# A change to a kernel

A Trainium2 kernel in raw Bass. Each change is traced through the code before it is run; then its result is given, and at the end why.

## The inputs

The reference program's inputs, by name, type and shape:

~~~text
x: float32 [8, 256, 128]
ctx_1024: float32 [8, 256, 128]
g_xattn: float32 [2]
g_ffn: float32 [2]
L0_xattn_Wq: float32 [128, 128]
L0_xattn_bq: float32 [128]
L0_xattn_Wk: float32 [128, 128]
L0_xattn_bk: float32 [128]
L0_xattn_Wv: float32 [128, 128]
L0_xattn_bv: float32 [128]
L0_xattn_Wo: float32 [128, 128]
L0_xattn_bo: float32 [128]
L0_ffn_integration_weight: float32 [128]
L0_ffn_mu: float32 [128]
L0_ffn_router_w1: float32 [128, 32]
L0_ffn_router_b1: float32 [32]
L0_ffn_router_w2: float32 [32, 8]
L0_ffn_router_b2: float32 [8]
L0_ffn_halt_w1: float32 [128, 32]
L0_ffn_halt_b1: float32 [32]
L0_ffn_halt_w2: float32 [32, 1]
L0_ffn_halt_b2: float32 [1]
L0_ffn_expert_w1: float32 [8, 256, 64]
L0_ffn_expert_b1: float32 [8, 64]
L0_ffn_expert_w2: float32 [8, 64, 384]
L0_ffn_expert_b2: float32 [8, 384]
L0_ffn_shared_w1: float32 [256, 64]
L0_ffn_shared_b1: float32 [64]
L0_ffn_shared_w2: float32 [64, 384]
L0_ffn_shared_b2: float32 [384]
L0_ffn_shared_weight: float32 []
L0_ffn_refine_w1: float32 [128, 256]
L0_ffn_refine_b1: float32 [256]
L0_ffn_refine_w2: float32 [256, 128]
L0_ffn_refine_b2: float32 [128]
L1_ffn_Wr: float32 [128, 8]
L1_ffn_br: float32 [8]
L1_ffn_W1: float32 [8, 128, 512]
L1_ffn_b1: float32 [8, 512]
L1_ffn_W2: float32 [8, 128, 512]
L1_ffn_b2: float32 [8, 512]
L1_ffn_W3: float32 [8, 512, 128]
L1_ffn_b3: float32 [8, 128]
~~~

## The kernel

This version passes the check below. Parts that the changes do not touch are left out, as marked.

~~~python
import math
from contextlib import ExitStack
import concourse.bass as bass
from concourse import mybir
F32 = mybir.dt.float32
F32R = mybir.dt.float32r
BF16 = mybir.dt.bfloat16
U32 = mybir.dt.uint32
U16 = mybir.dt.uint16
I32 = mybir.dt.int32
F8 = mybir.dt.float8e4
ALU = mybir.AluOpType
ACT = mybir.ActivationFunctionType
AX = mybir.AxisListType
B, S, D = 8, 256, 128
T = B * S
P = 128
NT = T // P
CH = 512
NC = T // CH
TC = CH // P
BC = CH // S
# ... lines 23 to 45 left out
W_BUFS, X_BUFS = 4, 12
# ... lines 47 to 50 left out
L = NC - 1
# ... lines 52 to 54 left out
        self.engine, self.semaphore, self.n = engine, semaphore, 0
    def then(self, instruction):
        instruction.then_inc(self.semaphore, 1)
        self.n += 1
    def wait(self):
        self.engine.wait_ge(self.semaphore, self.n)
def flamingo(nc, a, out):
    ctx = ExitStack()
    with ctx:
# ... lines 64 to 68 left out
        xn = sb("xn", [P, NT, D])
        xT = sb("xT", [P, T])
        ident = sb("ident", [P, P])
# ... lines 72 to 77 left out
        tg = sb("tg", [P, 4])
# ... lines 79 to 98 left out
        fw1 = sb("fw1", [P, 2 * D])
        fb1 = sb("fb1", [P, 2])
        fw2 = sb("fw2", [P, 2, D])
# ... lines 102 to 109 left out
        ctxT = sa("ctxT", [P, T])
# ... lines 111 to 120 left out
        qs = sa("qs", [P, PAIRS, T], BF16)
        ks = sa("ks", [P, PAIRS, T], BF16)
        v_all = xT[:].rearrange("p (t h d) -> p t h d", h=H, d=HD)
        v_aug = sa("v_aug", [P, BC, 2, H, 32])
# ... lines 125 to 133 left out
        stage_b = ExitStack()
        def sm(name, shape, dt=F32):
            return stage_b.enter_context(nc.sbuf_tensor(name, shape, dt))
# ... lines 137 to 142 stand in the diff
        weight = sm("weight", [P, 2, NC, CH])
        sig_g = sm("sig_g", [P, 3, CH])
        sig_a = sm("sig_a", [P, 3, CH])
# ... lines 146 to 149 left out
        w2t = sm("w2t", [P, 2, CH])
        logits = sm("logits", [P, NT, E])
        top = sm("top", [P, NT, E])
        top_at = sm("top_at", [P, NT, E], U32)
        top_atf = sm("top_atf", [P, NT, 2])
        gap = sm("gap", [P, NT])
        exp_gap = sm("exp_gap", [P, NT])
        shares1 = sm("shares1", [P, NT, 2])
        router_h = w1t[:, 0, :]
        route = w1t[:, 1:3, :].rearrange("p a n -> p (a n)").bitcast(BF16).rearrange("p (t n) -> p t n", n=P)
        stage_b.close()
# ... lines 161 to 168 stand in the diff
        iota8 = sc("iota8", [P, E])
        route_f = sc("route_f", [P, 16 * E + E * E + 2 * BLOCKS])
        thr = route_f[:, 0:16 * E].rearrange("p (e i) -> p e i", i=16)
        tri8 = route_f[:, 16 * E:16 * E + E * E].rearrange("p (e i) -> p e i", i=E)
        jcol = route_f[:, 16 * E + E * E:16 * E + E * E + BLOCKS]
        jrow = route_f[:, 16 * E + E * E + BLOCKS:16 * E + E * E + 2 * BLOCKS]
        route_b = sc("route_b", [P, 2 * P], BF16)
# ... lines 176 to 182 stand in the diff
        sums2 = sc("sums2", [P, B, 2])
        logits2 = sc("logits2", [P, NT, E])
        top2 = sc("top2", [P, NT, E])
        top2_at = sc("top2_at", [P, NT, E], U32)
        top2_atf = sc("top2_atf", [P, NT, 2])
        is_top = sc("is_top", [P, NT, 2, E], BF16)
        fresh = sc("fresh", [P, E])
        place = sc("place", [P, GR, E])
        slot_f = sc("slot_f", [P, NT * 2])
        slot = sc("slot", [P, NT * 2], U32)
# ... lines 193 to 206 left out
        late_table = sc("late_table", [P, LATE, 2], I32)
        gap2 = sc("gap2", [P, NT])
        w_top = sc("w_top", [P, NT, 2])
# ... lines 210 to 218 stand in the diff
        back = sc("back", [P, NT, 2, D])
        stage_c.close()
        stacked = nc.dram_tensor("stacked", [2, D, 6, T], BF16).ap()
        sorted_x = nc.dram_tensor("sorted_x", [SLOTS, ROW], F32).ap()
        sorted_y = nc.dram_tensor("sorted_y", [2 * T + SLOTS, D], F32).ap()
        psum = ctx.enter_context(nc.psum_tensor("psum", [P, 8, CH], F32))
        bank = [psum[:, i, :] for i in range(8)]
# ... lines 226 to 243 left out
        xn_ready = sem("xn_ready")
        xT_psum = sem("xT_psum")
        xT_ready = sem("xT_ready")
# ... lines 247 to 286 left out
        gelu_done = sem("gelu_done")
        masked_first = sem("masked_first")
        masked_second = sem("masked_second")
# ... lines 290 to 292 left out
        soft_done = sem("soft_done")
        gate_psum = sem("gate_psum")
        sigmoid_done = sem("sigmoid_done")
        state_ready = sem("state_ready")
        refine_psum = sem("refine_psum")
        refine_h_ready = sem("refine_h_ready")
        refined_psum = sem("refined_psum")
        x2_ready = sem("x2_ready")
# ... lines 301 to 344 left out
        fb2_ready = sem("fb2_ready")
# ... lines 346 to 349 left out
        def chunk(c):
            return slice(c * CH, (c + 1) * CH)
        ROUTE_AT = (5, 7)
        RANK_AT = NT * E
# ... lines 354 to 357 left out
        for c in range(NC):
            routing += [("routeT", c, 0)] + [("chosen", c, i) for i in range(8)] + [("weight", c, k) for k in range(2)]
# ... lines 360 to 365 left out
        def last_read(name, c, i=0):
# ... lines 367 to 375 left out
                return routeT_ready, d + 1
            if was == "weight":
                return weight_ready, 2 * d + j + 1
# ... lines 379 to 384 stand in the diff
        def _(sp):
            xv = a["x"].rearrange("(t p) f -> p t f", p=P)
            sp.dma_start(x[:, 0:TC, :], xv[:, 0:TC, :]).then_inc(x_in[0], 16)
            for dst, src in ((ident, a["ident"]), (wqT, a["wqT"]), (wkT, a["wkT"]), (wvT, a["wvT"])):
# ... lines 389 to 392 left out
            for dst, src in ((rw1, "rw1"), (rw2, "rw2"), (rb1, "rb1"), (ew1, "ew1"), (eb1, "eb1"), (ew2, "ew2"), (eb2, "eb2"),
                             (choice_rows, "choice_rows"), (sw1, "sw1"), (sb1, "sb1"), (sw2, "sw2"), (sb2, "sb2"), (hw2, "hw2"),
                             (mu, "mu"), (iota24, "iota24"), (fw1, "fw1"), (fb1, "fb1"), (fw2, "fw2")):
# ... lines 396 to 403 left out
            def stack_out(c):
                sp.wait_ge(parts_ready, c + 1)
                pc = parts[:, c]
                for s, r0, r1, lo in ((0, 0, 3, 0), (0, 3, 4, 2), (0, 4, 6, 1)):
                    sp.dma_start(stacked[s, :, r0:r1, chunk(c)], pc[:, s, lo:lo + r1 - r0, :]).then_inc(stacked_out[c], 16)
                for r0, r1, part in ((0, 3, 2), (3, 5, 1), (5, 6, 0)):
                    sp.dma_start(stacked[1, :, r0:r1, chunk(c)],
                                 pc[:, 1, part:part + 1, :].to_broadcast([P, r1 - r0, CH])).then_inc(stacked_out[c], 16)
            def stack_in(c):
                sp.wait_ge(stacked_out[c], 96)
                for h in range(2):
                    rows = slice(64 * h, 64 * h + ROWS)
                    view = stacked.rearrange("s (p a d) r n -> s a (d r) p n", a=2, d=HD)
                    sp.dma_start(qs[rows, :, chunk(c)], view[0, h, :, :, chunk(c)]).then_inc(stacks_in[c], 16)
                    sp.dma_start(ks[rows, :, chunk(c)], view[1, h, :, :, chunk(c)]).then_inc(stacks_in[c], 16)
# ... lines 419 to 440 left out
                place_maxima(b, 0)
                place_maxima(b, 1)
# ... lines 443 to 453 stand in the diff
                sp.dma_start(dst, src, allow_slow_non_contiguous=True).then_inc(small2_in, 16)
            def entry(j, field, most):
# ... lines 456 to 504 left out
        def _(pool):
# ... lines 506 to 526 left out
            def add_output_bias():
                pool.wait_ge(bo_gated, 1)
                pool.wait_ge(parts_ready, NC)
                for c in range(NC):
                    pool.wait_ge(xn_ready, c + 1)
                    xc = x[:, c * TC:(c + 1) * TC, :]
                    nc.gpsimd.tensor_tensor(xc, xc, bo[:].rearrange("p (o f) -> p o f", o=1).to_broadcast([P, TC, D]), ALU.add).then_inc(xb_ready, 1)
            def scale_weights():
# ... lines 535 to 540 left out
                for i in range(3):
                    part = eb2_parts[:, 0, :]
# ... lines 543 to 559 left out
                nc.gpsimd.tensor_tensor(fb2[:], fb2[:], iw[:], ALU.mult).then_inc(fb2_ready, 1)
            for b in range(B):
                if b % BC == 0:
                    pool.wait_ge(v_ready, b // BC + 1)
                if b >= BC:
                    pool.wait_ge(pv_done, GROUPS * (b - BC + 1))
# ... lines 566 to 580 left out
            for c in range(NC):
                pool.wait_ge(chosen_ready, 8 + 4 * c)
                pool.wait_ge(chosen_odd_ready, 4 * c)
                for j in range(4):
                    pool.wait_ge(masked_first, 4 * c + j + 1)
                    h1 = hidden[:, 1, j, c, :]
                    nc.gpsimd.tensor_tensor(h1, h1, chosen[:, 1, j, c, :], ALU.mult).then_inc(masked_second, 1)
            for c in range(NC):
                pool.wait_ge(xn_ready, NC + c + 1)
                pool.wait_ge(xT_psum, NC + c + 1)
                pool.wait_ge(fb2_ready, 1)
                xc = xn[:, c * TC:(c + 1) * TC, :]
                steps.then(nc.gpsimd.tensor_tensor(xc, xc, fb2[:].rearrange("p (o f) -> p o f", o=1).to_broadcast([P, TC, D]), ALU.add))
            for c in range(NC):
                n = NC + c
                for j in range(4):
                    e = 4 * n + j
                    pool.wait_ge(gelu_done, 5 * n + j + 1)
                    nc.gpsimd.tensor_tensor(hidden[:, 1, j, c, :], unmasked[:, e % 2, :], chosen[:, 1, j, c, :], ALU.mult).then_inc(masked_second, 1)
            rstd_of(2)
            def send_rows(c, groups):
# ... lines 602 to 604 left out
                pool.wait_ge(xn_ready, 3 * NC + c + 1)
# ... lines 606 to 625 left out
        def _(act):
# ... lines 627 to 630 left out
            nc.scalar.activation(tg[:], gates[:], ACT.Tanh).then_inc(tg_ready, 1)
            for c in range(NC):
                act.wait_ge(xT_psum, c + 1)
                nc.scalar.copy(xT[:, chunk(c)], bank[4 * (c % 2)][:]).then_inc(xT_ready, 1)
                act.wait_ge(qkv_psum, c + 1)
                for s in range(2):
# ... lines 637 to 639 left out
                    nc.scalar.activation(qk[:, s, :], ps[:], ACT.Identity, bias=qk_bias[:, s:s + 1]).then_inc(qk_high, 1)
                    nc.scalar.activation(parts[:, c, s, 2, :], ps[:], ACT.Identity, bias=qk_bias[:, s:s + 1]).then_inc(qk_high, 1)
            def copy_columns(c):
                act.wait_ge(xT_psum, NC + c + 1)
                act.wait_ge(v_aug_ready, 4 * (c + 1))
                nc.scalar.copy(xT[:, chunk(c)], bank[min(c, 2)][:]).then_inc(xT_ready, 1)
            for n, (what, b, h) in enumerate(slots):
                act.wait_ge(s2_ready, n + 1)
                if what == "max":
                    if b:
                        act.wait_ge(max_rows_in[h], 64 * b)
                    nc.scalar.copy(maxT[:, h, :], s2[n % 2].bitcast(BF16)[0:16, 0:S]).then_inc(exp_done, 1)
# ... lines 652 to 661 left out
            def first_gelu(c, j):
                m = 5 * c + j
                act.wait_ge(hidden_psum, m + 1)
                if j < 4:
                    nc.scalar.activation(hidden[:, 1, j, c, :], bank[m % 2][:], ACT.Gelu, bias=eb1[:, j:j + 1]).then_inc(gelu_done, 1)
                else:
                    nc.scalar.activation(shared_h[:, c, :], bank[m % 2][0:96, :], ACT.Gelu, bias=sb1[:, 0:1]).then_inc(gelu_done, 1)
            def router_gelu(rows, n):
                act.wait_ge(router_psum, n)
                nc.scalar.activation(router_h[rows, :], bank[3][rows, :], ACT.Gelu, bias=rb1[rows, 0:1]).then_inc(router_h_ready, 1)
            def copy_route(c):
                act.wait_ge(routeT_psum, c + 1)
                nc.scalar.copy(routeT[:, c, :], routing_bank("routeT", c).bitcast(BF16)[:, 0:CH]).then_inc(routeT_ready, 1)
            def keep_choice(c, i):
                act.wait_ge(chosen_psum, 8 * c + i + 1)
                nc.scalar.activation(chosen[:, i // 4, i % 4, c, :], routing_bank("chosen", c, i), ACT.Copy, saturate=False).then_inc(chosen_ready, 1)
            def keep_weights(c):
                for k in range(2):
                    act.wait_ge(weight_psum, 2 * c + k + 1)
                    nc.scalar.copy(weight[:, k, c, :], routing_bank("weight", c, k)).then_inc(weight_ready, 1)
# ... lines 682 to 686 left out
            copy_columns(L)
            first_gelu(1, 2)
            router_gelu(slice(32 * L, P), NC)
# ... lines 690 to 699 left out
            def gelus(c):
                n = NC + c
                for j in range(4):
                    e = 4 * n + j
                    act.wait_ge(hidden_psum, 5 * n + j + 1)
                    act.wait_ge(masked_first, e - 1)
                    act.wait_ge(masked_second, e - 1)
                    nc.scalar.activation(unmasked[:, e % 2, :], bank[(5 * n + j) % 2][:], ACT.Gelu, bias=eb1[:, j:j + 1]).then_inc(gelu_done, 1)
                act.wait_ge(hidden_psum, 5 * n + 5)
                nc.scalar.activation(shared_h[:, c, :], bank[(5 * n + 4) % 2][0:96, :], ACT.Gelu, bias=sb1[:, 0:1]).then_inc(gelu_done, 1)
            def softplus(it, c):
                for k in range(3):
# ... lines 712 to 716 left out
                    nc.scalar.activation(t, t, ACT.Ln, bias=1.0).then_inc(ln_done, 1)
            def sigmoids(it, c):
                n = NC * it + c
                if n:
                    act.wait_ge(state_ready, n)
                outs = [(halt, hb2[:, 0:1])] + [(sig_g[:, k, :], sb2[:, 2:3] if k == 0 else 0.0) for k in range(3)]
                if it:
                    outs += [(sig_a[:, k, :], sb2[:, 0:1] if k == 0 else 0.0) for k in range(3)]
                for i, (dst, bias) in enumerate(outs):
# ... lines 726 to 731 stand in the diff
                        gelus(c)
# ... lines 733 to 748 stand in the diff
                tc = slice(c * TC, (c + 1) * TC)
                nc.scalar.copy(xp[:, tc, 1, 0:D], xp[:, tc, 0, 0:D]).then_inc(second_rows, 1)
            def second_weights(c):
                act.wait_ge(gap2_ready, c + 1)
# ... lines 753 to 758 stand in the diff
                    second_weights(ROUTE_AT.index(b - 1))
                if b < B:
                    act.wait_ge(negmax2_ready, b + 1)
                    if b >= 2:
                        act.wait_ge(probsT_psum, b - 1)
                    for q in range(2):
                        last = nc.scalar.activation(probs2[:, b % 2, q, :], bank[b % 2][:, q * S:(q + 1) * S], ACT.Exp,
                                                    bias=negmax2[:, b, q:q + 1], accum_out=sums2[:, b, q:q + 1])
                    last.then_inc(exp2_done, 1)
                if b > 0:
# ... lines 769 to 771 left out
                    nc.scalar.copy(probsT[:, (b - 1) % 2, :, :].rearrange("p k q -> p (k q)"), bank[2 + (b - 1) % 2][:]).then_inc(probsT_ready, 1)
# ... lines 773 to 775 left out
            def copy_rowsT(j):
# ... lines 777 to 779 left out
                nc.scalar.copy(xbT[:, j % 2, :], bank[6 + j % 2][:, 0:P]).then_inc(xbT_ready, 1)
            copy_rowsT(0)
            copy_rowsT(1)
            for j in range(BLOCKS):
# ... lines 784 to 786 left out
                for m in range(MT):
                    nc.scalar.activation(silu_g[:, j % 2, m, :], bank[j % 2][:, m * P:(m + 1) * P], ACT.Silu,
                                         bias=wb[:, j % W_BUFS, B1_AT + m:B1_AT + m + 1]).then_inc(silu_done, 1)
                if j + 2 < BLOCKS:
                    copy_rowsT(j + 2)
            for c in range(NC):
                act.wait_ge(shareT_psum, c + 1)
                nc.scalar.copy(shareT[:, c, :], bank[6 + c % 2][0:E, :]).then_inc(shareT_ready, 1)
        @block.vector
        def _(dve):
            steps = Chain(dve, dve_step)
            def layer_norm_stats(c):
                for t in range(c * TC, (c + 1) * TC):
                    steps.then(nc.vector.bn_stats(stats[:, t, :], x[:, t, :]))
                steps.wait()
                for t in range(c * TC, (c + 1) * TC):
                    last = nc.vector.bn_aggr(meanvar[:, t, :], stats[:, t, :])
                last.then_inc(stats_ready, 1)
            def layer_norm_apply(c, n):
                dve.wait_ge(rstd_ready, n)
                for t in range(c * TC, (c + 1) * TC):
                    last = nc.vector.tensor_scalar(xn[:, t, :], x[:, t, :], meanvar[:, t, 0:1], rstd[:, t:t + 1],
                                                   ALU.subtract, ALU.mult)
                last.then_inc(xn_ready, 1)
            def layer_norm_rows(c):
# ... lines 812 to 815 left out
                last.then_inc(xn_ready, 1)
# ... lines 817 to 826 left out
            nc.vector.tensor_scalar(bo[:], bo[:], tg[:, 0:1], None, ALU.mult).then_inc(bo_gated, 1)
            for c in range(NC):
                dve.wait_ge(qkv_psum, c + 1)
                vb = bank[4 * (c % 2) + 3][:].rearrange("p (t f) -> p t f", f=D)
                nc.vector.tensor_tensor(v_all[:, c * TC:(c + 1) * TC].rearrange("p t h d -> p t (h d)"), vb,
                                        bv[:].rearrange("p (o f) -> p o f", o=1).to_broadcast([P, TC, D]), ALU.add).then_inc(v_ready, 1)
# ... lines 833 to 871 left out
            def residual(b):
                dve.wait_ge(y_psum, b + 1)
                if b % BC == 0:
                    dve.wait_ge(xb_ready, b // BC + 1)
                xb = x[:, 2 * b:2 * b + 2, :].rearrange("p t f -> p (t f)")
                nc.vector.scalar_tensor_tensor(xb, o[b % 2][:, 0:2 * D], tg[:, 0:1], xb, ALU.mult, ALU.add).then_inc(x1_ready, 1)
# ... lines 878 to 900 left out
            def choose_experts(c):
                tc = slice(c * TC, (c + 1) * TC)
                dve.wait_ge(logits_psum, c + 1)
                nc.vector.tensor_tensor(logits[:, tc, :], routing_bank("logits", c)[:, 0:TC * E].rearrange("p (t e) -> p t e", e=E),
                                        rb2[:].rearrange("p (o e) -> p o e", o=1).to_broadcast([P, TC, E]), ALU.add).then_inc(logits_read, 1)
# ... lines 906 to 919 left out
            def weigh_choices(c):
# ... lines 921 to 931 left out
                for r in range(3):
                    part = route[:, tc, 64 + r:P:32]
# ... lines 934 to 960 left out
            def mask_first(it, c):
# ... lines 962 to 964 left out
                for j in range(4):
                    e = 4 * (NC * it + c) + j
                    dve.wait_ge(gelu_done, 5 * (NC * it + c) + j + 1)
                    src = unmasked[:, e % 2, :] if it else hidden[:, 1, j, c, :]
                    nc.vector.tensor_tensor(hidden[:, 0, j, c, :], src, chosen[:, 0, j, c, :], ALU.mult).then_inc(masked_first, 1)
            def keep_odd_choices(c):
                for i in range(1, 8, 2):
                    dve.wait_ge(chosen_psum, 8 * c + i + 1)
                    nc.vector.tensor_copy(chosen[:, i // 4, i % 4, c, :], routing_bank("chosen", c, i), saturate=False).then_inc(chosen_odd_ready, 1)
# ... lines 974 to 977 left out
            def softplus(it, c):
                def capped(k):
                    u = 3 * (NC * it + c) + k
                    dve.wait_ge(soft_psum, u + 1)
                    nc.vector.tensor_scalar(soft[:, k, c % 2, :], bank[2 + u % 3][:], sb2[:, 1:2] if k == 0 else 0.0, CAP,
                                            ALU.add, ALU.min).then_inc(capped_ready, 1)
                def uncapped(k):
# ... lines 985 to 987 left out
                    nc.vector.scalar_tensor_tensor(t, bank[2 + u % 3][:], sb2[:, 1:2] if k == 0 else 0.0, t, ALU.add, ALU.max).then_inc(soft_done, 1)
# ... lines 989 to 994 left out
            def scale_first(c):
                s = [soft[:, k, c % 2, :] for k in range(3)]
                dve.wait_ge(soft_done, 3 * c + 3)
# ... lines 998 to 1001 left out
            def first_step(c):
                s = [soft[:, k, c % 2, :] for k in range(3)]
                t = [w1t[:, k, :] for k in range(3)]
                xc, vc, u = xT[:, chunk(c)], v[:, c, :], w2t[:, 0, :]
                dve.wait_ge(sigmoid_done, gate_use(0, c) + 1)
                steps.wait()
                steps.then(nc.vector.scalar_tensor_tensor(u, xc, mu[:, 0:1], halt[:], ALU.subtract, ALU.mult))
                dve.wait_ge(sigmoid_done, gate_use(0, c) + 2)
                steps.then(nc.vector.tensor_tensor(t[0], s[0], sig_g[:, 0, :], ALU.mult))
                steps.wait()
                steps.then(nc.vector.tensor_tensor(s[0], s[0], s[1], ALU.add))
                steps.wait()
                steps.then(nc.vector.tensor_tensor(s[0], s[0], s[2], ALU.add))
                steps.wait()
                steps.then(nc.vector.scalar_tensor_tensor(vc, s[0], -1.0, u, ALU.mult, ALU.mult))
                for k in range(1, 3):
                    dve.wait_ge(sigmoid_done, gate_use(0, c) + 2 + k)
                    steps.then(nc.vector.tensor_tensor(t[k], s[k], sig_g[:, k, :], ALU.mult))
                    steps.wait()
                    steps.then(nc.vector.tensor_tensor(t[0], t[0], t[k], ALU.add))
# ... lines 1022 to 1024 left out
                nc.vector.tensor_tensor(xc, xc, t[0], ALU.add).then_inc(state_ready, 1)
            def scale_second(c):
                dve.wait_ge(soft_done, 3 * (NC + c) + 3)
                for k in range(3):
                    sk = soft[:, k, c % 2, :]
                    steps.then(nc.vector.scalar_tensor_tensor(sk, xT[:, chunk(c)], mu[:, 0:1], sk, ALU.subtract, ALU.mult))
            def second_step(c):
                s = [soft[:, k, c % 2, :] for k in range(3)]
                t = [w1t[:, k, :] for k in range(3)]
                xc, vc = xT[:, chunk(c)], v[:, c, :]
                for k in range(3):
                    dve.wait_ge(sigmoid_done, gate_use(1, c) + 2 + k)
                    gate = sig_g[:, k, :]
                    if k == 0:
# ... lines 1039 to 1044 stand in the diff
                    steps.wait()
                    steps.then(nc.vector.tensor_tensor(t[k], t[k], s[k], ALU.subtract))
                    steps.wait()
                    steps.then(nc.vector.tensor_tensor(t[k], t[k], sig_g[:, k, :], ALU.mult))
                    steps.wait()
                    if k:
                        steps.then(nc.vector.tensor_tensor(t[0], t[0], t[k], ALU.add))
                        steps.wait()
# ... lines 1053 to 1058 stand in the diff
                        mask_first(it, c)
# ... lines 1060 to 1078 stand in the diff
                steps.wait()
                steps.then(nc.vector.tensor_scalar(sums2[:, b, :], sums2[:, b, :], tg[:, 1:2], None, ALU.mult))
                steps.wait()
                dve.wait_ge(fused_psum, b + 1)
                for q in range(2):
                    xt = x[:, 2 * b + q, :]
                    last = nc.vector.scalar_tensor_tensor(xt, bank[4 + b % 2][:, q * D:(q + 1) * D], sums2[:, b, q:q + 1], xt, ALU.mult, ALU.add)
                last.then_inc(x3_ready, 1)
            def choose(c):
# ... lines 1088 to 1090 left out
                nc.vector.tensor_tensor(lg, bank[7][:, c * TC * E:(c + 1) * TC * E].rearrange("p (t e) -> p t e", e=E),
                                        br[:].rearrange("p (o e) -> p o e", o=1).to_broadcast([P, TC, E]), ALU.add).then_inc(counts_read, 1)
# ... lines 1093 to 1107 left out
                steps.then(nc.vector.tensor_reduce(fresh[:], is_top[:, tc, :, :].rearrange("p t k e -> p e (t k)"), AX.X, ALU.add))
                steps.wait()
                nc.vector.tensor_tensor(seen[:, c + 1, :], seen[:, c, :], fresh[:], ALU.add).then_inc(seen_ready, 1)
            def weights_of(c):
                tc = slice(c * TC, (c + 1) * TC)
                first, second, exps = xp[:, tc, 0, D + 1], xp[:, tc, 1, D + 1], w_top[:, tc, 1]
                dve.wait_ge(w2nd_ready, c + 1)
                steps.then(nc.vector.tensor_scalar(gap2[:, tc], exps, 1.0, None, ALU.add))
# ... lines 1116 to 1119 left out
                nc.vector.scalar_tensor_tensor(second, gap2[:, tc], tg[:, 3:4], exps, ALU.mult, ALU.mult).then_inc(weighed, 1)
# ... lines 1121 to 1132 left out
            def blocks_of(which):
# ... lines 1134 to 1140 left out
                steps.then(nc.vector.tensor_reduce(nblocks[:], filled[:], AX.X, ALU.add))
# ... lines 1142 to 1144 left out
                steps.then(nc.vector.tensor_reduce(ends[:], upto[:], AX.X, ALU.add))
                steps.wait()
            def table_of(table, n, ready):
# ... lines 1148 to 1152 left out
                steps.then(nc.vector.tensor_reduce(e, p, AX.X, ALU.add))
                steps.wait()
                steps.then(nc.vector.tensor_reduce(at, d, AX.X, ALU.add))
                steps.then(nc.vector.tensor_copy(table[:, :, 0], e))
                steps.wait()
                nc.vector.scalar_tensor_tensor(table[:, :, 1], at, first_at[:, 0:1], jrow[:, 0:n], ALU.add, ALU.add).then_inc(ready, 1)
            def early_blocks():
# ... lines 1160 to 1162 left out
                steps.then(nc.vector.tensor_scalar(jump[:], nblocks[:], -float(P), float(REGION), ALU.mult, ALU.add))
# ... lines 1164 to 1168 left out
            def late_blocks():
# ... lines 1170 to 1175 left out
                steps.then(nc.vector.tensor_scalar(jump[:], jump[:], float(P), float(REGION), ALU.mult, ALU.add))
                steps.wait()
                table_of(late_table, LATE, late_ready)
            for b in range(B + 2):
                if b < B:
# ... lines 1181 to 1186 stand in the diff
                        dve.wait_ge(x3_ready, b - 1)
                        layer_norm_stats(b // BC - 1)
                    if b % BC == 0 and b > BC:
                        layer_norm_rows(b // BC - 2)
# ... lines 1191 to 1204 left out
            steps.then(nc.vector.tensor_tensor(shares[:], is_top[:], xp[:, :, :, D + 1:ROW].to_broadcast([P, NT, 2, E]),
                                               ALU.mult))
            steps.wait()
            nc.vector.tensor_tensor(share[:], shares[:, :, 0, :], shares[:, :, 1, :], ALU.add).then_inc(share_ready, 1)
# ... lines 1209 to 1213 left out
            for j in range(BLOCKS):
# ... lines 1215 to 1217 left out
                for m in range(MT):
                    dve.wait_ge(silu_done, MT * j + m + 1)
                    nc.vector.scalar_tensor_tensor(gated[:, j % 2, m, :], bank[2 + j % 2][:, m * P:(m + 1) * P],
                                                   wb[:, j % W_BUFS, B2_AT + m:B2_AT + m + 1], silu_g[:, j % 2, m, :],
                                                   ALU.add, ALU.mult).then_inc(gated_ready, 1)
# ... lines 1223 to 1225 left out
            for c in range(NC):
                dve.wait_ge(bias3_psum, c + 1)
                xc = x[:, c * TC:(c + 1) * TC, :].rearrange("p t f -> p (t f)")
                nc.vector.tensor_tensor(xc, xc, bank[c][:], ALU.add).then_inc(bias3_added, 1)
            dve.wait_ge(bias3_added, NC)
            for c in range(NC):
# ... lines 1232 to 1235 left out
                nc.vector.tensor_tensor(x[:, tc, :], x[:, tc, :], back[:, tc, 1, :], ALU.add).then_inc(added, 1)
        @block.tensor
        def _(pe):
            pe.wait_ge(consts_in, 16 * N_CONSTS)
            for c in range(NC):
                bk = [bank[4 * (c % 2) + i] for i in range(4)]
                pe.wait_ge(xn_ready, c + 1)
# ... lines 1243 to 1247 left out
                last.then_inc(xT_psum, 1)
# ... lines 1249 to 1254 left out
                pe.wait_ge(xT_ready, c + 1)
                nc.tensor.matmul(bk[1][:], wqT[:], xT[:, chunk(c)], start=True, stop=True).then_inc(qkv_psum, 1)
# ... lines 1257 to 1309 left out
            def transpose_chunk(c, norm, at):
                pe.wait_ge(xn_ready, NC * norm + c + 1)
                for t in range(TC):
                    last = nc.tensor.transpose(bank[at][:, t * P:(t + 1) * P], xn[:, c * TC + t, :], ident[:])
                last.then_inc(xT_psum, 1)
            def router(c):
                if c == 0:
                    pe.wait_ge(weights_in, 16 * N_WEIGHTS)
                pe.wait_ge(xT_ready, NC + c + 1)
                nc.tensor.matmul(bank[3][32 * c:32 * c + 32, :], rw1[:], xT[:, chunk(c)], start=True, stop=True).then_inc(router_psum, 1)
# ... lines 1320 to 1329 left out
            for b in range(B):
                for h in range(H):
# ... lines 1332 to 1336 left out
                    if h in PAIR_AFTER:
                        n = PAIRS * b + LEAD + PAIR_AFTER.index(h)
                        if n < B * PAIRS:
                            if n % (BC * PAIRS) == 0:
                                pe.wait_ge(stacks_in[n // (BC * PAIRS)], 64)
# ... lines 1342 to 1369 left out
            def hidden_unit(it, c, j):
                m = 5 * (NC * it + c) + j
                if m == 0:
                    pe.wait_ge(xT_ready, NC + 2)
                if m >= 2:
                    pe.wait_ge(gelu_done, m - 1)
# ... lines 1376 to 1396 left out
            def spread_choice(c, i):
                pe.wait_ge(*last_read("chosen", c, i))
                nc.tensor.matmul(routing_bank("chosen", c, i), choice_sel[:, i // 4, i % 4, :], routeT[:, c, :],
                                 start=True, stop=True).then_inc(chosen_psum, 1)
# ... lines 1401 to 1415 left out
            pe.wait_ge(xT_ready, NC + L)
# ... lines 1417 to 1432 left out
            def hidden_units(it, c):
                pe.wait_ge(state_ready, c + 1)
                for j in range(5):
                    hidden_unit(it, c, j)
            def controller(dst, k, part, c):
                cols = slice(part * D, (part + 1) * D)
# ... lines 1439 to 1444 left out
            def soft_parts(it, c):
                n = NC * it + c
                pe.wait_ge(gelu_done, 5 * n + 5)
                pe.wait_ge(masked_first, 4 * n + 4)
                pe.wait_ge(masked_second, 4 * n + 4)
                for k in range(3):
                    u = 3 * n + k
                    if u >= 3:
                        pe.wait_ge(soft_done, u - 2)
                    controller(bank[2 + u % 3][:], k, 1, c).then_inc(soft_psum, 1)
            def gate_parts(it, c):
                for i in range(7 if it else 4):
                    w = gate_use(it, c) + i
                    if w == 0:
                        pe.wait_ge(weight_ready, 2 * NC)
                        pe.wait_ge(chosen_odd_ready, 4 * L)
                    if w >= 3:
                        pe.wait_ge(sigmoid_done, w - 2)
                    dst = bank[5 + w % 3][:]
                    if i == 0:
                        last = nc.tensor.matmul(dst, hw2[:], shared_h[:, c, :], start=True, stop=True)
# ... lines 1466 to 1503 stand in the diff
                    pe.wait_ge(xT_ready, 3 * NC + c)
                for t in range(TC):
                    last = nc.tensor.transpose(bank[6][:, t * P:(t + 1) * P], xp[:, c * TC + t, 0, 0:D], ident[:])
                last.then_inc(xT_psum, 1)
            def route_logits(c):
                if c == 0:
                    pe.wait_ge(small2_in, 16 * N_SMALL2)
                pe.wait_ge(xT_ready, 3 * NC + c + 1)
                if c:
                    pe.wait_ge(counts_read, READS.index(("choose", c)))
                for t in range(TC):
                    n = c * TC + t
                    last = nc.tensor.matmul(bank[7][:, n * E:(n + 1) * E], xT[:, n * P:(n + 1) * P], wr[:], start=True, stop=True)
                last.then_inc(logits2_psum, 1)
            def route_ranks(c):
# ... lines 1519 to 1530 left out
                if c in TOTAL_OF:
                    at = TOTAL_AT + TOTAL_OF[c] * E
                    pe.wait_ge(seen_ready, c + 1)
# ... lines 1534 to 1548 stand in the diff
                    if d >= 2:
                        pe.wait_ge(probsT_ready, d - 1)
                    for k in range(2):
                        for q in range(2):
                            last = nc.tensor.transpose(bank[2 + d % 2][:, k * S + q * P:k * S + (q + 1) * P],
                                                       probs2[:, d % 2, q, k * P:(k + 1) * P], ident[:])
                    last.then_inc(probsT_psum, 1)
                if b > 1:
# ... lines 1557 to 1560 left out
                    for q in range(2):
                        for k in range(2):
                            last = nc.tensor.matmul(bank[4 + d % 2][:, q * D:(q + 1) * D], probsT[:, d % 2, k, q * P:(q + 1) * P],
                                                    ctxm[:, 2 * d + k, :], start=(k == 0), stop=(k == 1))
# ... lines 1565 to 1575 left out
            pe.wait_ge(xT_ready, 4 * NC)
            pe.wait_ge(counts_read, len(READS))
            pe.wait_ge(totals_read, len(TOTAL_OF))
            def rows_T(j):
# ... lines 1580 to 1582 left out
                nc.tensor.transpose(bank[6 + j % 2][:, 0:P], xb[:, j % X_BUFS, 0:D], ident[:]).then_inc(xbT_psum, 1)
            def up(j):
# ... lines 1585 to 1594 left out
            def down(j):
# ... lines 1596 to 1625 left out
def lay_out(i, np):
    x = i["x"].reshape(T, D)
    context = i["ctx_1024"].reshape(T, D)
# ... lines 1629 to 1703 left out
~~~

## The check

Each version is built for the chip and then run in the instruction-level simulator with its race detector on. The run must end, and the outputs must be finite and agree with the reference within bounds. A version can fail by a data race, a semaphore race, a deadlock, NaN or inf, wrong values, a read of memory that it has not written, or a refusal by the build. The simulator fills memory that was never written with NaN and refuses most reads of bytes that still belong to an earlier tile.

## Change 1, to the kernel above

~~~diff
--- before.py
+++ after.py
@@ -137,6 +137,7 @@
         hidden = sm("hidden", [P, 2, 4, NC, CH])
         hidden_end = nc.sbuf_base
         chosen = sm("chosen", [P, 2, 4, NC, CH], F8)
+        chosen_end = nc.sbuf_base
         shared_h = sm("shared_h", [96, NC, CH])
         soft = sm("soft", [P, 3, 2, CH])
         v = sm("v", [P, NC, CH])
@@ -161,8 +162,9 @@
         stage_c = ExitStack()
         def sc(name, shape, dt=F32):
             return stage_c.enter_context(nc.sbuf_tensor(name, shape, dt))
-        ctxT2 = sc("ctxT2", [P, T])
-        ctxm = sc("ctxm", [P, NT, D])
+        context = chosen[:].rearrange("p k j c n -> p (k j c n)").bitcast(F32)
+        ctxT2 = context[:, 0:T]
+        ctxm = context[:, T:2 * T].rearrange("p (t f) -> p t f", f=D)
         b3 = sc("b3", [E, D])
         wr = sc("wr", [P, E])
         br = sc("br", [P, E])
@@ -176,7 +178,6 @@
         before, ones = route_b[:, 0:P], route_b[:, P:2 * P]
         seen = sc("seen", [P, NC + 1, E], BF16)
         xp = sc("xp", [P, NT, 2, ROW])
-        assert nc.sbuf_base <= hidden_end
         probs2 = sc("probs2", [P, 2, 2, S])
         probsT = sc("probsT", [P, 2, 2, S])
         negmax2 = sc("negmax2", [P, B, 2])
@@ -210,9 +211,11 @@
         shares = sc("shares", [P, NT, 2, E])
         share = sc("share", [P, NT, E])
         shareT = sc("shareT", [E, NC, CH])
+        xbT = sc("xbT", [P, 2, P])
+        assert nc.sbuf_base <= hidden_end
+        sc("under_context", [P, (chosen_end - nc.sbuf_base) // 4])
         wb = sc("wb", [P, W_BUFS, WCOLS])
         xb = sc("xb", [P, X_BUFS, ROW])
-        xbT = sc("xbT", [P, 2, P])
         silu_g = sc("silu_g", [P, 2, MT, P])
         gated = sc("gated", [P, 2, MT, P])
         yb = sc("yb", [P, X_BUFS, D])
@@ -379,6 +382,9 @@
             if by_scalar(d, j):
                 return chosen_ready, j + 1 if d == 0 else 8 + 4 * (d - 1) + j // 2 + 1
             return chosen_odd_ready, 4 * (d - 1) + j // 2 + 1
+        def refine_bank(c, part, m=0):
+            first = 6 if c == L else 0
+            return bank[first + (m if part == "up" else 0 if part == "down" else 1)]
         def gate_use(it, c):
             return (4 + 3 * it) * c + 4 * NC * it
         @block.sync
@@ -443,11 +449,13 @@
             sp.wait_ge(x1_ready, B)
             sp.dma_start(sorted_x.rearrange("(a b) f -> a (b f)", a=16 * (SLOTS // P)),
                          a["slots"].rearrange("(a b) f -> a (b f)", a=16 * (SLOTS // P))).then_inc(slots_cleared, 16)
-            sp.wait_ge(gate_psum, gate_use(1, NC))
+            sp.wait_ge(masked_first, 8 * NC)
+            sp.wait_ge(masked_second, 8 * NC)
             sp.dma_start(ctxT2[:], a["ctxT"]).then_inc(ctx2_in, 16)
             cv = a["ctx"].rearrange("(t p) f -> p t f", p=P)
             for c in range(NC):
                 sp.dma_start(ctxm[:, c * TC:(c + 1) * TC, :], cv[:, c * TC:(c + 1) * TC, :]).then_inc(ctx2_in, 16)
+            sp.wait_ge(gate_psum, gate_use(1, NC))
             for dst, src in ((wr[:], a["wr"]), (br[:], a["br"].partition_broadcast(P)), (b3[:], a["b3"]), (iota8[:], a["iota8"]),
                              (route_f[:], a["route_f"]), (route_b[:].bitcast(U16), a["route_b"]), (seen[:, 0, :].bitcast(U16), a["seen0"]),
                              (xp[:, :, :, D:D + 1].rearrange("p t k o -> p (t k) o").bitcast(U32), a["home"])):
@@ -726,6 +734,17 @@
                     w = gate_use(it, c) + i
                     act.wait_ge(gate_psum, w + 1)
                     nc.scalar.activation(dst[:] if i == 0 else dst, bank[5 + w % 3][:], ACT.Sigmoid, bias=bias).then_inc(sigmoid_done, 1)
+                    if it and c and i == 4:
+                        copy_columns2(c - 1)
+            def refine_gelus(c):
+                for m in range(2):
+                    act.wait_ge(refine_psum, 2 * c + m + 1)
+                    if c and m == 0:
+                        act.wait_ge(refined_psum, c)
+                    nc.scalar.activation(w2t[:, m, :], refine_bank(c, "up", m)[:], ACT.Gelu, bias=fb1[:, m:m + 1]).then_inc(refine_h_ready, 1)
+            def copy_columns2(c):
+                act.wait_ge(xT_psum, 2 * NC + c + 1)
+                nc.scalar.copy(xT[:, chunk(c)], refine_bank(c, "columns")[:]).then_inc(xT_ready, 1)
             for it in range(2):
                 if it:
                     for c in range(NC):
@@ -733,16 +752,10 @@
                 for c in range(NC):
                     nc.scalar.preload_act_table_set("natural_log_exp_and_others")
                     softplus(it, c)
+                    if it and c:
+                        refine_gelus(c - 1)
                     sigmoids(it, c)
-            for c in range(NC):
-                for m in range(2):
-                    act.wait_ge(refine_psum, 2 * c + m + 1)
-                    if c >= 1 and m == 0:
-                        act.wait_ge(refined_psum, c)
-                    nc.scalar.activation(w2t[:, m, :], bank[m][:], ACT.Gelu, bias=fb1[:, m:m + 1]).then_inc(refine_h_ready, 1)
-            for c in range(NC):
-                act.wait_ge(xT_psum, 2 * NC + c + 1)
-                nc.scalar.copy(xT[:, chunk(c)], bank[4 + c][:]).then_inc(xT_ready, 1)
+            refine_gelus(L)
             def copy_xT3(c):
                 act.wait_ge(xT_psum, 3 * NC + c + 1)
                 nc.scalar.copy(xT[:, chunk(c)], bank[6][:]).then_inc(xT_ready, 1)
@@ -753,6 +766,8 @@
                 tc = slice(c * TC, (c + 1) * TC)
                 nc.scalar.activation(w_top[:, tc, 1], gap2[:, tc], ACT.Exp).then_inc(w2nd_ready, 1)
             for b in range(B + 1):
+                if b == 4:
+                    copy_columns2(L)
                 if b in ROUTE_AT:
                     copy_xT3(ROUTE_AT.index(b))
                 if b - 1 in ROUTE_AT:
@@ -1039,6 +1054,8 @@
                         steps.then(nc.vector.tensor_scalar(gate, gate, shared_w[:, 2:3], None, ALU.mult))
                     else:
                         steps.then(nc.vector.tensor_tensor(gate, gate, weight[:, k - 1, c, :], ALU.mult))
+                if c:
+                    layer_norm_apply(c - 1, 2 * NC + c)
                 for k in range(3):
                     dve.wait_ge(sigmoid_done, gate_use(1, c) + 5 + k)
                     steps.then(nc.vector.tensor_tensor(t[k], vc, sig_a[:, k, :], ALU.mult))
@@ -1053,6 +1070,15 @@
                 steps.then(nc.vector.scalar_tensor_tensor(t[0], t[0], DT, halt[:], ALU.mult, ALU.mult))
                 steps.wait()
                 nc.vector.tensor_tensor(xc, xc, t[0], ALU.add).then_inc(state_ready, 1)
+            def add_refined(c):
+                xc = x[:, c * TC:(c + 1) * TC, :].rearrange("p t f -> p (t f)")
+                base = xn[:, c * TC:(c + 1) * TC, :].rearrange("p t f -> p (t f)")
+                steps.then(nc.vector.scalar_tensor_tensor(xc, base, tg[:, 2:3], xc, ALU.mult, ALU.add))
+                steps.wait()
+                dve.wait_ge(refined_psum, c + 1)
+                nc.vector.scalar_tensor_tensor(xc, refine_bank(c, "down")[:], tg[:, 2:3], xc, ALU.mult, ALU.add).then_inc(x2_ready, 1)
+                dve.wait_ge(x2_ready, c + 1)
+                layer_norm_stats(c)
             for it in range(2):
                 if it:
                     for c in range(NC):
@@ -1060,19 +1086,9 @@
                 for c in range(NC):
                     softplus(it, c)
                     (scale_second if it else scale_first)(c)
+                    if it and c:
+                        add_refined(c - 1)
                     (second_step if it else first_step)(c)
-            for c in range(NC):
-                xc = x[:, c * TC:(c + 1) * TC, :].rearrange("p t f -> p (t f)")
-                base = xn[:, c * TC:(c + 1) * TC, :].rearrange("p t f -> p (t f)")
-                steps.then(nc.vector.scalar_tensor_tensor(xc, base, tg[:, 2:3], xc, ALU.mult, ALU.add))
-                steps.wait()
-                dve.wait_ge(refined_psum, c + 1)
-                nc.vector.scalar_tensor_tensor(xc, bank[2 + c % 2][:], tg[:, 2:3], xc, ALU.mult, ALU.add).then_inc(x2_ready, 1)
-                dve.wait_ge(x2_ready, c + 1)
-                layer_norm_stats(c)
-                if c:
-                    layer_norm_apply(c - 1, 2 * NC + c)
-            layer_norm_apply(NC - 1, 3 * NC)
             def fuse(b):
                 dve.wait_ge(exp2_done, b + 1)
                 steps.then(nc.vector.reciprocal(sums2[:, b, :], sums2[:, b, :]))
@@ -1181,6 +1197,10 @@
                     dve.wait_ge(scores_psum, b + 1)
                     nc.vector.tensor_reduce(negmax2[:, b, :], bank[b % 2][:].rearrange("p (q k) -> p q k", q=2), AX.X, ALU.max,
                                             negate=True).then_inc(negmax2_ready, 1)
+                if b == 1:
+                    add_refined(L)
+                if b == 3:
+                    layer_norm_apply(L, 3 * NC)
                 if b > 1:
                     fuse(b - 2)
                     if b % BC == 1:
@@ -1466,38 +1486,46 @@
                     else:
                         last = controller(dst, (i - 1) % 3, 2 if i < 4 else 0, c)
                     last.then_inc(gate_psum, 1)
+                    if it and c and i == 1:
+                        refine_down(c - 1)
+                    if it and c and i == 4:
+                        transpose_refined(c - 1)
+            def refine_up(c):
+                if c == 0:
+                    pe.wait_ge(fb2_ready, 1)
+                    pe.wait_ge(gelu_done, 10 * NC)
+                elif c < L:
+                    pe.wait_ge(x2_ready, c)
+                    pe.wait_ge(xT_ready, 2 * NC + c)
+                else:
+                    pe.wait_ge(sigmoid_done, gate_use(1, NC))
+                pe.wait_ge(state_ready, NC + c + 1)
+                for m in range(2):
+                    nc.tensor.matmul(refine_bank(c, "up", m)[:], fw1[:, m * P:(m + 1) * P], xT[:, chunk(c)], start=True, stop=True).then_inc(refine_psum, 1)
+            def refine_down(c):
+                pe.wait_ge(refine_h_ready, 2 * c + 2)
+                for t in range(TC):
+                    for m in range(2):
+                        last = nc.tensor.matmul(refine_bank(c, "down")[:, t * D:(t + 1) * D], w2t[:, m, t * P:(t + 1) * P], fw2[:, m, :],
+                                                start=(m == 0), stop=(m == 1))
+                last.then_inc(refined_psum, 1)
+            def transpose_refined(c):
+                pe.wait_ge(xn_ready, 2 * NC + c + 1)
+                for t in range(TC):
+                    last = nc.tensor.transpose(refine_bank(c, "columns")[:, t * P:(t + 1) * P], xn[:, c * TC + t, :], ident[:])
+                last.then_inc(xT_psum, 1)
             for it in range(2):
                 if it:
                     for c in range(NC):
                         hidden_units(it, c)
                 for c in range(NC):
                     soft_parts(it, c)
+                    if it and c:
+                        refine_up(c - 1)
                     gate_parts(it, c)
-            pe.wait_ge(fb2_ready, 1)
-            for c in range(NC):
-                pe.wait_ge(state_ready, NC + c + 1)
-                if c == 0:
-                    pe.wait_ge(soft_done, 6 * NC)
-                for m in range(2):
-                    if c:
-                        pe.wait_ge(refine_h_ready, 2 * (c - 1) + m + 1)
-                    nc.tensor.matmul(bank[m][:], fw1[:, m * P:(m + 1) * P], xT[:, chunk(c)], start=True, stop=True).then_inc(refine_psum, 1)
-                pe.wait_ge(refine_h_ready, 2 * c + 2)
-                if c >= 2:
-                    pe.wait_ge(x2_ready, c - 1)
-                for t in range(TC):
-                    for m in range(2):
-                        last = nc.tensor.matmul(bank[2 + c % 2][:, t * D:(t + 1) * D], w2t[:, m, t * P:(t + 1) * P], fw2[:, m, :],
-                                                start=(m == 0), stop=(m == 1))
-                last.then_inc(refined_psum, 1)
             pe.wait_ge(soft_done, 6 * NC)
-            pe.wait_ge(sigmoid_done, gate_use(1, NC))
-            for c in range(NC):
-                transpose_chunk(c, 2, 4 + c)
-            pe.wait_ge(xT_ready, 3 * NC)
             pe.wait_ge(ctx2_in, 16 * (NC + 1))
-            pe.wait_ge(x2_ready, NC)
-            pe.wait_ge(refine_h_ready, 2 * NC)
+            pe.wait_ge(x2_ready, L)
             def rows_to_columns(c):
                 pe.wait_ge(xn_ready, 3 * NC + c + 1)
                 if c:
@@ -1534,15 +1562,23 @@
                     last = nc.tensor.matmul(bank[7][:, at:at + E], ones, seen[:, c + 1, :], start=True, stop=True)
                 last.then_inc(rank_psum, 1)
             for b in range(B + 2):
+                if b == 4:
+                    transpose_refined(L)
+                if b == 5:
+                    pe.wait_ge(x2_ready, NC)
                 if b in (5, 7, 9):
                     rows_to_columns((b - 5) // 2)
                 if b < B:
                     if b >= 2:
                         pe.wait_ge(exp2_done, b - 1)
+                    pe.wait_ge(xT_ready, 2 * NC + b // BC + 1)
                     for q in range(2):
                         last = nc.tensor.matmul(bank[b % 2][:, q * S:(q + 1) * S], xT[:, (2 * b + q) * P:(2 * b + q + 1) * P],
                                                 ctxT2[:, b * S:(b + 1) * S], start=True, stop=True)
                     last.then_inc(scores_psum, 1)
+                if b == 1:
+                    refine_up(L)
+                    refine_down(L)
                 if 0 < b <= B:
                     d = b - 1
                     pe.wait_ge(exp2_done, d + 1)
~~~

### Trace

1. Hunks in order, with NC=4, L=3, TC=4, BC=2, B=8.
 - `chosen_end` is recorded after `chosen`.
 - `ctxT2`/`ctxm` become views of `chosen`'s bytes.
 - The assert on `hidden_end` moves below `xbT`; the `under_context` filler pushes `wb`, `xb` and later tiles past `chosen`.
 - `refine_bank`: for c<3, up 0/1, down 0, columns 1; for c=3, up 6/7, down 6, columns 7.
 - SP: context loads wait for `masked_first`/`masked_second` 32; the `gate_psum` wait moves after them.
 - ACT: `copy_columns2(c-1)` goes after sigmoid i=4 and `refine_gelus(c-1)` before `sigmoids`; chunk 3's copy goes at b=4.
 - DVE: `layer_norm_apply(c-1)` goes inside `second_step(c)` and `add_refined(c-1)` before it; chunk 3 goes at b=1 and b=3.
 - PE: `refine_up`, `refine_down` and `transpose_refined` go into the second controller pass; chunk 3 goes at b=1 and b=4. The waits `xT_ready 3*NC`, `x2_ready NC`, `refine_h_ready 2*NC` and `sigmoid_done gate_use(1, NC)` ahead of the scores go. `xT_ready 2*NC + b//BC + 1` is added per b.

2. Views. `chosen` is 2·4·4·512 one-byte elements, 16384 bytes per partition, or 4096 fp32. `ctxT2` takes 2048 and `ctxm` 16·128=2048. They fit exactly.

3. Are `chosen`'s bytes free when the context arrives? Each pass makes 4·4 increments of each mask semaphore, so 32 is the total of both passes. Printed readers of `chosen` are the mask multiplies on DVE and Pool. The controller's body is left out, so whether it reads `chosen` cannot be told; nothing printed says so.

4. Space. The lower part loses 16384 bytes and gains `xbT`, 1024 bytes. The sum up to `hidden_end` (65536 bytes for `hidden`) includes left-out tiles and cannot be formed. The large printed ones, `probs2` 4096, `probsT` 4096, `shareT` 8192 and `xp` (16·2·ROW·4), leave room if ROW is near 130. The small constants loaded into `hidden`'s bytes still follow `gate_psum` 44.

5. Deadlock in the second pass, c=1? PE: `soft_parts(1,1)`, `refine_up(0)` (`gelu_done` 40, `state_ready` 5), gates 0 and 1, `refine_down(0)`, gates 2 to 4, `transpose_refined(0)`, gates 5 and 6. ACT: softplus, `refine_gelus(0)`, sigmoids 0 to 4, `copy_columns2(0)`, sigmoids 5 and 6. DVE: `add_refined(0)` needs `refined_psum` 1; `second_step(1)` needs sigmoids 1 to 3, then normalizes chunk 0 and raises `xn_ready` to 9. The transpose needs 9, which needs only sigmoids through i=3. Gate 3 waits for sigmoid 0 and gate 4 for sigmoid 1. No cycle arises. `rstd_of(2)` follows Pool's masks, which need only gelus already issued.

6. Banks within the loop. `refine_down(c)` overwrites bank 0 after `refine_h_ready` 2c+2, so both gelus have read. `refine_up(1)` waits for `x2_ready` 1 (bank 0 read) and `xT_ready` 9 (bank 1 read). `refine_up(2)` waits for 2 and 10. Soft parts use 2 to 4 and gates 5 to 7, so these do not meet. `w2t` is guarded by `refined_psum` c before each rewrite. Those accesses close.

7. Chunk 3. `refine_up(3)` at b=1 waits for `sigmoid_done` 7·4+16=44, so banks 6 and 7 are free. Bank 6 is reused at b=5 after `x2_ready` 4. Bank 7 is transposed into at b=4 after `xn_ready` 12, and `route_logits` waits for `xT_ready` 13, beyond the chunk 3 copy, which is number 12. ACT stays in `refine_gelus(3)` until PE finishes scores 0 and 1; those need no exp. The new per-b wait at b=6 needs 12, raised at ACT's b=4 after PE's b=4 transpose. No cycle.

8. What do the removed waits leave for banks 0 and 1 at the start of the score loop? The last users are chunk 2's. `refine_down(2)` writes bank 0 and DVE reads it in `add_refined(2)`, raising `x2_ready` to 3; `pe.wait_ge(x2_ready, L)` covers that. `transpose_refined(2)`, after gate i=4 of c=3, writes bank 1 (`refine_bank(2, "columns")` gives 0+1). ACT reads bank 1 with `nc.scalar.copy(xT[:, chunk(c)], refine_bank(c, "columns")[:])` after sigmoid i=4, raising `xT_ready` to 2·4+3=11.

9. When does PE next write bank 1? At b=1, `bank[b % 2]` is bank 1. Its wait is `xT_ready, 2 * NC + b // BC + 1` = 8+0+1 = 9, which chunk 0's copy already met. The value 11 is first required at b=4.

10. Could another PE wait imply that the chunk 2 copy has ended?
 - Gate 5 of c=3 has w=16+21+5=42 and waits for `sigmoid_done` 40: sigmoid i=2.
 - Gate 6 has w=43 and waits for 41: sigmoid i=3. The copy follows sigmoid i=4, value 42, so neither covers it.
 - `soft_done` 24 comes from chunk 3's softplus, before its sigmoids.
 - `ctx2_in` follows only the masks and earlier SP work now, since the `gate_psum` wait sits after the context loads.
 - `x2_ready` 3 is raised by `add_refined(2)`, before `second_step(3)` and before the transpose itself.
 - `exp2_done` is waited for only from b≥2, or after the scores at b=1. `refine_up(L)`'s `sigmoid_done` 44 would imply the copy, but stands after `scores(1)` in the b=1 body.
 - At b=0 the body has only the bank 0 scores; the printed loop has no further wait there.

11. So PE's scores for b=1 write bank 1 on all 128 partitions while ACT's read of chunk 2's columns from that bank is unordered with them. The Trainium skill's PSUM page says a TensorE write and a ScalarE read in one bank and quadrant at the same time is a collision, and that the hardware does not arbitrate. Being on separate engines, no queue order helps. The copy also feeds `xT` chunk 2, so an overwrite would corrupt its scores.

12. Remaining places. Moving `wb` and its neighbours over `shared_h`, `soft`, `v` and others meets late users; their load lines are partly left out. `stats_ready` and `xn_ready` keep order: chunk 3 of the third norm at b=1 and b=3, the fourth norm's stats at b=3 after it and rows at b=4.

13. Forecast: the views, counts and queue orders appear sound. The one missing order is bank 1 between `copy_columns2(2)` and `scores(1)`, which holds on every schedule as an absence of ordering, so the race detector should report it. The assert on `hidden_end` is only a remote risk.

Verdict before the run: it fails with a data race (chance of passing: 8 in 100).

### Result

The version failed with a data race.

~~~text
PsumBankConflict: PSUM bank conflict (core 0): PE WRITE(psum) and the earlier Activation READ(psum) both use PSUM bank 1, partitions 0-31, and nothing orders them: the earlier instruction is Activation instruction #347 and engine PE is only synchronized with Activation instructions through #345.
Prior Instruction I-2967 : ACT TensorCopy wait:S[xT_psum]>=11 out=[dt.float32@xT_set+1024:[[2048, 128], [1, 512]]] in=[dt.float32@psum_set+512:[[4096, 128], [1, 512]]]  update:S[xT_ready]++1
Current Instruction I-7395 :  PE Matmult wait:S[xT_ready]>=9 out=[dt.float32@psum_set+512:[[4096, 128], [1, 256]]] in=[dt.float32@chosen_set+256:[[4096, 128], [1, 256]], dt.float32@xT_set+256:[[2048, 128], [1, 128]]] start_tensor_calc=True stop_tensor_calc=True tile_size=(128, 128) tile_position=(0, 0) 
~~~

## Trying a fix

Steps 8 to 10 found this. PE's matmul waiting for `xT_ready` 9 is `scores(1)` into bank 1; Activation #347, waiting for `xT_psum` 11, is `copy_columns2(2)` reading bank 1. A repair must make PE wait for `xT_ready` 11 at b=1; b=0 uses only bank 0.

~~~diff
--- before.py
+++ after.py
@@ -1572,5 +1572,5 @@
                     if b >= 2:
                         pe.wait_ge(exp2_done, b - 1)
-                    pe.wait_ge(xT_ready, 2 * NC + b // BC + 1)
+                    pe.wait_ge(xT_ready, 2 * NC + (L if b == 1 else b // BC + 1))
                     for q in range(2):
                         last = nc.tensor.matmul(bank[b % 2][:, q * S:(q + 1) * S], xT[:, (2 * b + q) * P:(2 * b + q + 1) * P],
~~~

At b=1 the wait becomes 11, reached when the chunk 2 copy ends, so bank 1 is free. That copy needs `xT_psum` 11 and sigmoid 4 of chunk 3, both issued before the score loop, so no cycle arises. Values 10 at b=2 and b=3 are already met. The remaining risk is a second fault in the moved tiles or chunk 3's late steps, whose left-out users cannot be checked; the printed orders appear closed. Chance of passing: 82 in 100.

The patched version passed the check.

The run confirms that waiting for `xT_ready` 11 at b=1 orders the bank 1 write and exposes no second fault in this check; the patched version was not run on a chip. This cures the fault without excess order: `scores(0)` may still overlap chunk 2's copy, and only the unsafe overlap of `scores(1)` with that copy is given up. The views, layout and queue order of the change stay, passing together, not proven singly. The sentence before the patch that a repair must wait for `xT_ready` 11 is too strict: a wait before `scores(1)` for `sigmoid_done` 44, which by step 10 implies the copy, would order the pair too.

## Why change 1 failed

The rule that decides the case comes from the message and the Trainium skill's PSUM page: accesses by two engines to one bank and quadrant must be ordered. By that page an overlap on a chip raises a collision and the read returns wrong data.

Before the change, the third norm's columns went to banks 4 to 7, and `pe.wait_ge(xT_ready, 3 * NC)` held PE until all four copies had ended, ahead of any score.

The trace in hindsight. Steps 8 to 11 decided it and hold: the pair of accesses, the values 9 and 11, and the last sigmoid that PE had seen. Step 3 could not see the controller's body, step 4 could not form its sum, and step 12 left later tiles to lines left out. The patched version keeps the views, the new layout and the queue order, so in the simulator its pass settles those doubts and the deadlock question of steps 5 and 7. It settles nothing about the chip.

To carry over. When a PSUM result is moved to another bank and a blanket wait before the next phase is split per iteration, check for each bank that its next writer is ordered after the last reader, by that reader's own count or by another wait that implies it; the count its operands need may not be enough.
